# A change to a kernel

A Trainium2 kernel in raw Bass. Each change is traced through the code before it is run; then its result is given, and at the end why.

## The inputs

From the reference program:

~~~python
kernel_name = 'mk_adaln_d1_jaxref_r8_7e6d00'
_drawn_inputs = setup_inputs
def setup_inputs(seed: int=0):
    np.random.seed(seed)
    _w = jnp.asarray
    def _L0_attn_setup():
        import jax, jax.numpy as jnp
        import numpy as np
        B, S, D = (8, 256, 128)
        EPS = 1e-07
        def _loc_weights(steps):
            idx = jnp.arange(steps)
            location = jnp.abs(idx[None, :] - idx[:, None]).astype(jnp.float32)
            lw = 1.0 / (location + EPS) * (location != 0).astype(jnp.float32)
            return lw
        key = jax.random.key(seed)
        kx, kw = jax.random.split(key)
        x = jax.random.normal(kx, (B, S, D), dtype=jnp.float32)
        limit = float(np.sqrt(6.0 / (D + D)))
        W = jax.random.uniform(kw, (D, D), dtype=jnp.float32, minval=-limit, maxval=limit)
        b = jnp.zeros((D,), dtype=jnp.float32)
        return {'x': x, 'W': W, 'b': b}
    _L0_attn_in = _L0_attn_setup()
    def _L0_ffn_setup():
        import jax, jax.numpy as jnp
        import numpy as np
        D_MODEL, D_FF, N_EXPERTS, TOP_K = (128, 512, 8, 2)
        BATCH, SEQ = (2, 256)
        key = jax.random.key(seed)
        ks = jax.random.split(key, 10)
        s = 0.02
        return {'x': jax.random.normal(ks[0], (BATCH, SEQ, D_MODEL), jnp.float32), 'Wg': jax.random.normal(ks[1], (D_MODEL, N_EXPERTS), jnp.float32) * s, 'W1': jax.random.normal(ks[2], (N_EXPERTS, D_MODEL, D_FF), jnp.float32) * s, 'b1': jnp.zeros((N_EXPERTS, D_FF), jnp.float32), 'W2': jax.random.normal(ks[3], (N_EXPERTS, D_FF, D_MODEL), jnp.float32) * s, 'b2': jnp.zeros((N_EXPERTS, D_MODEL), jnp.float32), 'Ws1': jax.random.normal(ks[4], (D_MODEL, D_FF), jnp.float32) * s, 'bs1': jnp.zeros((D_FF,), jnp.float32), 'Ws2': jax.random.normal(ks[5], (D_FF, D_MODEL), jnp.float32) * s, 'bs2': jnp.zeros((D_MODEL,), jnp.float32)}
    _L0_ffn_in = _L0_ffn_setup()
    _L0_c = _w((lambda *s: np.random.randn(*s).astype(np.float32) * 0.05)(8, 128))
    _L0_wmod = _w((lambda *s: np.random.randn(*s).astype(np.float32) * 0.05)(128, 6 * 128) * 128 ** (-0.5))
    _d = {'L0_attn_x': _L0_attn_in['x'], 'L0_attn_W': _L0_attn_in['W'], 'L0_attn_b': _L0_attn_in['b'], 'L0_ffn_Wg': _L0_ffn_in['Wg'], 'L0_ffn_W1': _L0_ffn_in['W1'], 'L0_ffn_b1': _L0_ffn_in['b1'], 'L0_ffn_W2': _L0_ffn_in['W2'], 'L0_ffn_b2': _L0_ffn_in['b2'], 'L0_ffn_Ws1': _L0_ffn_in['Ws1'], 'L0_ffn_bs1': _L0_ffn_in['bs1'], 'L0_ffn_Ws2': _L0_ffn_in['Ws2'], 'L0_ffn_bs2': _L0_ffn_in['bs2'], 'L0_c': _L0_c, 'L0_wmod': _L0_wmod}
    _x0 = _d['L0_attn_x']
    _d['L0_attn_x'] = jax.random.normal(jax.random.fold_in(jax.random.key(seed), 1), (8, 1024, 128), dtype=_x0.dtype)
    del _x0
    return _d
def setup_inputs(seed=0):
    import zlib
    import numpy as np
    out = dict(_drawn_inputs(seed))
    spreads = {'L0_attn_b': (0.0, 0.8),
     'L0_ffn_b1': (0.0, 0.8),
     'L0_ffn_b2': (0.0, 0.462),
     'L0_ffn_bs1': (0.0, 0.8),
     'L0_ffn_bs2': (0.0, 0.336)}
    factors = {'L0_attn_W': 8.0,
     'L0_ffn_Wg': 2.872,
     'L0_ffn_W1': 5.207,
     'L0_ffn_W2': 4.073,
     'L0_ffn_Ws1': 3.706,
     'L0_ffn_Ws2': 2.849}
    for name, (base, spread) in spreads.items():
        noise = np.random.default_rng([zlib.crc32(name.encode()), seed]).standard_normal(out[name].shape)
        drawn = base * np.exp(spread * noise) if base else spread * noise
        out[name] = jnp.asarray(drawn.astype(out[name].dtype))
    for name, factor in factors.items():
        out[name] = (out[name] * factor).astype(out[name].dtype)
    return out
~~~

## The kernel

This version passes the check below. Parts that the changes do not touch are left out, as marked.

~~~python
from contextlib import ExitStack
import numpy as np
import concourse.bass as bass
from concourse import mybir
F32 = mybir.dt.float32
F32R = mybir.dt.float32r
I32 = mybir.dt.int32
U32 = mybir.dt.uint32
ALU = mybir.AluOpType
ACT = mybir.ActivationFunctionType
AX = mybir.AxisListType
P = 128
B, S, D = 8, 1024, 128
G = S // P
T = B * S
E, F = 8, 512
C = F // P
TILE = 512
SMALL = 256
K = TILE // P
REGION = T + SMALL
ROW = D + 2
# ... lines 23 to 25 left out
SPARE = E * REGION
X_ROWS = SPARE + SMALL
# ... lines 28 to 32 left out
EPS_ATT = 1e-7
# ... lines 34 to 53 left out
class Chain:
    def __init__(self, eng, sem, start):
        self.eng, self.sem, self.start, self.n = eng, sem, start, 0
    def __call__(self, ins, wait=True):
        ins.then_inc(self.sem, 1)
        self.n += 1
        if wait:
            self.eng.wait_ge(self.sem, self.now())
    def now(self):
        return self.start + self.n
def adaln_moe(nc, x, c_t, wmod, w_att, b_att, wg, packs, out):
    with ExitStack() as ctx:
        def sb(name, shape, dt=F32):
            return ctx.enter_context(nc.sbuf_tensor(name, shape, dt))
        def ps(name, shape):
            return ctx.enter_context(nc.psum_tensor(name, shape, F32))
        def sem(name):
            return ctx.enter_context(nc.semaphore(name))
        rows_x = nc.dram_tensor("rows_x", [X_ROWS, ROW], F32).ap()
# ... lines 73 to 75 left out
        before = sb("before", [P, P])
# ... lines 77 to 92 left out
        mod = sb("mod", [P, B, 5, D])
# ... lines 94 to 105 left out
        xhat, xhat2 = (rows_all[:, i * S:(i + 1) * S].rearrange("p (g d) -> p g d", g=G) for i in range(2))
        h2_ts = rows_all[:, 2 * S:3 * S]
        row_2 = rows_all[:, 3 * S:3 * S + G * ROW].rearrange("p (g r) -> p g r", g=G)
        w_exp = [w_ring[:, i * PACK:(i + 1) * PACK] for i in range(RING)]
        w_exp += [rows_all[:, i * PACK:(i + 1) * PACK] for i in range(CYCLE - RING)]
        half_sign = xhat2
# ... lines 112 to 121 left out
        row_1 = sb("row_1", [P, G, ROW])
        last_1 = work[:, 4 * S:4 * S + G * ROW].rearrange("p (g r) -> p g r", g=G)
        last_2 = work[:, 4 * S + G * ROW:4 * S + 2 * G * ROW].rearrange("p (g r) -> p g r", g=G)
        logits = sb("logits", [P, G, E])
        top_v = sb("top_v", [P, G, E])
        top_i = sb("top_i", [P, G, E], U32)
        top_f = sb("top_f", [P, G, E])
# ... lines 129 to 140 stand in the diff
        w_first = sb("w_first", [P, G])
        w_second = sb("w_second", [P, G])
        count = sb("count", [P, E])
        rest = sb("rest", [P, E])
        count_i = sb("count_i", [P, E], I32)
        tiles_i = sb("tiles_i", [P, E], I32)
# ... lines 147 to 152 left out
        table_e = sb("table_e", [P, LARGE_TILES, 2], I32)
        table_r = sb("table_r", [P, LARGE_TILES, 2], I32)
        pad_at = sb("pad_at", [P, E], I32)
        small_at = RING * K * ROW
# ... lines 157 to 162 stand in the diff
            tile_x.append(small_rows[i].rearrange("p (k r) -> p k r", r=ROW))
        tags = [sb(f"tags{i}", [P, rows_of(i) // P, 2]) for i in range(CYCLE)]
# ... lines 165 to 213 left out
        score_used = sem("score_used")
        tanh_done = sem("tanh_done")
        exp_done = sem("exp_done")
        prob_ready = sem("prob_ready")
# ... lines 218 to 227 left out
        ln2_h = sem("ln2_h")
        second_rows = sem("second_rows")
        last_second = sem("last_second")
# ... lines 231 to 235 left out
        route_step = sem("route_step")
        chosen_ready = sem("chosen_ready")
        gap_ready = sem("gap_ready")
        gap_exp = sem("gap_exp")
        rank_ps_ready = sem("rank_ps_ready")
# ... lines 241 to 247 stand in the diff
        table_ready = sem("table_ready")
        padded = sem("padded")
# ... lines 250 to 271 left out
        front_stored = sem("front_stored")
        stored = sem("stored")
# ... lines 274 to 280 stand in the diff
        block = ctx.enter_context(nc.Block())
        def wait(eng, on, count):
            if not isinstance(count, int) or count > 0:
                eng.wait_ge(on, count)
        def exists(b):
            return not isinstance(b, int) or 0 <= b < B
# ... lines 287 to 289 left out
        def wait_alone(eng, *waits):
            for on, v in waits:
                if not isinstance(v, int) or v > 0:
                    eng.wait_ge(on, v)
                    eng.sem_inc(places_passed, 1)
        @block.sync
        def _(sp):
            for b in range(B):
                sp.dma_start(res[:, b * G:(b + 1) * G, :].rearrange("p g d -> p (g d)"), x_v[:, b, :]).then_inc(x_in[min(b, 2)], 16)
            sp.dma_start(w_shared[:, :], packs[E]).then_inc(shared_loaded, 16)
            def load_weights(j, pos):
                e = sp.value_load(table_e[0:1, :, :].rearrange("p m o -> p (m o)")[:, bass.ds(j, 1)], min_val=0, max_val=E - 1)
                sp.dma_start(w_exp[pos][:, :], packs[bass.ds(e, 1), :, :].rearrange("e p n -> (e p) n")).then_inc(w_loaded[pos], 16)
            def load_rows(j, pos):
                n = rows_of(pos)
                r = sp.value_load(table_r[0:1, :, :].rearrange("p m o -> p (m o)")[:, bass.ds(j, 1)], min_val=0, max_val=X_ROWS - n)
                sp.dma_start(tile_x[pos][:, :, :].rearrange("p k r -> p (k r)"),
                             rows_x[bass.ds(r, n), :].rearrange("(p k) r -> p (k r)", p=P)).then_inc(x_loaded[pos], 16)
            sp.wait_ge(const_ready, 1)
            sp.dma_start(rows_x[SPARE:X_ROWS, :].rearrange("(p k) r -> p (k r)", p=P),
                         pad_rows[:, :, :].rearrange("p k r -> p (k r)")).then_inc(padded, 16)
            sp.wait_ge(counted, 1)
            for e in range(E):
                at = sp.value_load(pad_at[0:1, e:e + 1], min_val=0, max_val=SPARE - SMALL)
                sp.dma_start(rows_x[bass.ds(at, SMALL), :].rearrange("(p k) r -> p (k r)", p=P),
                             pad_rows[:, :, :].rearrange("p k r -> p (k r)")).then_inc(padded, 16)
            sp.wait_ge(table_ready, 1)
# ... lines 317 to 323 stand in the diff
            for pos in range(RING, CYCLE):
                load_weights(pos, pos)
                load_rows(pos, pos)
            def load(i, pos):
                j = CYCLE * i + pos
                wait_alone(sp, (xt_ps_ready, j - CYCLE + 1), (tagged, j - CYCLE + 1))
                load_rows(j, pos)
                wait_alone(sp, (y_evac, FRONT + j - CYCLE + 1))
                load_weights(j, pos)
            with sp.Fori(1, CYCLES - 1) as i:
# ... lines 334 to 337 left out
            for par in range(RING):
                sp.wait_ge(y_sent[par], sent_in_all(par))
            def load_results(b, half):
                for k in range(2):
                    sp.dma_start(z_half[half][k], z_v[k, bass.ds(b, 1), :, half * TILE:(half + 1) * TILE]
                                 .rearrange("b p n -> (b p) n")).then_inc(z_loaded[half], 16)
            def store(b, half):
                sp.wait_ge(results_added, 2 * b + half + 1 - FRONT)
                sp.wait_ge(fin_ready, 2 * b + half + 1 - FRONT)
                sp.dma_start(out_v[bass.ds(b, 1), :, half * TILE:(half + 1) * TILE].rearrange("b p n -> (b p) n"),
                             res[:, bass.ds(b * G + K * half, K), :].rearrange("p g d -> p (g d)")).then_inc(stored, 16)
# ... lines 349 to 356 left out
            sp.wait_ge(stored, 16 * (SHARED_TILES - FRONT))
        @block.gpsimd
        def _(pool):
# ... lines 360 to 380 left out
            step(nc.gpsimd.memset(h_ones[:, :, :, D:D + 1], 1.0), wait=False)
            pool.wait_ge(const_step, step.now())
# ... lines 383 to 389 stand in the diff
                                allow_small_or_imprecise_dtypes=True), wait=False)
            step(nc.gpsimd.iota(region_at[:, :], pattern=[[REGION, E]], base=0, channel_multiplier=0,
# ... lines 392 to 394 left out
            step(nc.gpsimd.iota(pad_rows[:, :, D:D + 1].bitcast(I32), pattern=[[0, SMALL // P]], base=NOWHERE, channel_multiplier=0))
            nc.gpsimd.tensor_copy(carry[0:1, :], region_at[0:1, :]).then_inc(const_ready, 1)
            def modulation(b0, b1, start):
                pool.wait_ge(mod_evac, 2 * b1)
                step = Chain(pool, mod_step, start)
                for at in (0, 2):
                    shift_, scale = (mod[:, b0:b1, at + i, :] for i in range(2))
                    gate = att_gate[:, b0:b1, :] if at == 0 else mod[:, b0:b1, 4, :]
                    sz = half_sign[:, b0:b1, :]
                    step(nc.gpsimd.tensor_scalar(scale, scale, 1.0, None, ALU.add), wait=False)
# ... lines 405 to 408 left out
                    if at == 0:
                        step(nc.gpsimd.tensor_tensor(scale, scale, gate, ALU.mult), wait=False)
                        step(nc.gpsimd.tensor_tensor(shift_, shift_, gate, ALU.mult))
                return start + step.n
            def gate_rows(b, par):
# ... lines 414 to 416 left out
                scale = mod[:, bass.ds(b, 1), 1, :].to_broadcast([P, G, D])
                shift_ = mod[:, bass.ds(b, 1), 0, :].to_broadcast([P, G, D])
                nc.gpsimd.tensor_tensor(h, xhat[:, :, :], scale, ALU.mult).then_inc(gate_step, 1)
                pool.wait_ge(gate_step, b + 1)
                nc.gpsimd.tensor_tensor(h, h, shift_, ALU.add).then_inc(gated, 1)
# ... lines 422 to 424 left out
                pool.wait_ge(ln2_pool_step, b + 1)
                nc.gpsimd.tensor_tensor(rstd2[:, :], rstd2[:, :], minus_half[:, 0:G], ALU.pow).then_inc(ln2_rstd, 1)
# ... lines 427 to 487 stand in the diff
                for k in range(rows_of(pos) // P):
                    nc.gpsimd.indirect_dma_start(rows_z[:, :], bass.IndirectOffsetOnAxis(ap=tags[pos][:, k, 0:1].bitcast(I32), axis=0),
# ... lines 490 to 498 left out
            def load_front(b, par):
                for k in range(2):
                    nc.gpsimd.dma_start(z_front[par][k], z_v[k, bass.ds(b, 1), :, :].rearrange("b p n -> (b p) n")).then_inc(front_loaded[par], 16)
            def combine_front(b, i, par):
                pool.wait_ge(front_loaded[par], 32 * (i + 1))
                step = Chain(pool, front_step, 3 * b)
                gate = mod[:, bass.ds(b, 1), 4, :].to_broadcast([P, G, D])
# ... lines 506 to 510 left out
                wait_alone(pool, (front_step, step.now()))
# ... lines 512 to 523 left out
        def _(act):
# ... lines 525 to 530 left out
            nc.scalar.activation(silu[:, :], c_sb[:, :], ACT.Exp, scale=-1.0).then_inc(silu_exp, 1)
            act.wait_ge(distance_ready, 1)
            nc.scalar.activation(lw[:, :], lw_mask[:, :], ACT.Abs).then_inc(distance_abs, 1)
            def modulation(n0, n1):
                for n in range(n0, n1):
                    act.wait_ge(mod_ps_ready, n + 1)
                    if n % 2 == 0:
                        nc.scalar.activation(att_gate[:, n // 2, :], value[:, n % 3, 2 * D:3 * D], ACT.Copy)
                        nc.scalar.activation(mod[:, n // 2, 0:2, :].rearrange("p m d -> p (m d)"),
                                             value[:, n % 3, 0:2 * D], ACT.Copy).then_inc(mod_evac, 1)
                    else:
                        nc.scalar.activation(mod[:, n // 2, 2:5, :].rearrange("p m d -> p (m d)"),
                                             value[:, n % 3, 0:3 * D], ACT.Copy).then_inc(mod_evac, 1)
            def normalise(b):
# ... lines 545 to 547 left out
                for g in range(G):
                    at = b * G + g
                    ins = nc.scalar.activation(xhat[:, g, :], res[:, bass.ds(at, 1), :].rearrange("p o d -> p (o d)"), ACT.Identity,
                                               scale=rstd[:, bass.ds(at, 1)], bias=shift[:, bass.ds(at, 1)])
                ins.then_inc(ln1_xhat, 1)
            def transposed(b, par, half, bank=misc[:, :]):
                wait_alone(act, (ht_ps_ready, 2 * b + half + 1))
                at = slice(half * 512, half * 512 + 512)
                nc.scalar.activation(h_f[half], bank, ACT.Identity,
                                     scale=mod_col[:, 2, bass.ds(b, 1)], bias=mod_col[:, 0, bass.ds(b, 1)]).then_inc(ht_ready, 1)
                act.wait_ge(ht_ready, 2 * b + half + 1)
                nc.scalar.activation(h_hi[par][:, at], h_f[half], ACT.Copy).then_inc(h_hi_ready, 1)
# ... lines 560 to 563 left out
            def weights(b, t):
                act.wait_ge(score_used, G * b + t + 1)
                nc.scalar.activation(prob[:, t % 4, :], prob[:, t % 4, :], ACT.Tanh).then_inc(tanh_done, 1)
                act.wait_ge(tanh_done, G * b + t + 1)
# ... lines 568 to 574 stand in the diff
                wait_alone(act, (h2t_ps_ready, 2 * b + half + 1))
                nc.scalar.activation(h2_ts[:, half * 512:half * 512 + 512], bank, ACT.Identity,
                                     scale=mod_col[:, 3, bass.ds(b, 1)], bias=mod_col[:, 1, bass.ds(b, 1)]).then_inc(h2t_staged, 1)
            def keep_h2t(b):
                wait_alone(act, (h2t_staged, 2 * b + 2))
                nc.scalar.activation(h2_t[:, bass.ds(b * S, S)], h2_ts[:, :], ACT.Copy).then_inc(h2t_kept, 1)
# ... lines 581 to 583 left out
            def batch(b, par):
                if exists(b + 1) and not (isinstance(b, int) and b == 0):
                    transposed(b + 1, 1 - par, 0)
                weights(b, 0)
                if isinstance(b, int) and b == 0:
# ... lines 589 to 624 left out
            nc.scalar.activation(watt_hi[:, :], watt_sb[:, :], ACT.Copy).then_inc(watt_hi_ready, 1)
# ... lines 626 to 630 left out
            def split_x(n, par, src):
                wait(act, up_ready, C * (n - 1))
                rows = src.shape[-1]
                nc.scalar.activation(xt_hi[par][:, 0:rows], src, ACT.Copy).then_inc(x_hi_ready, 1)
            def split_w(par, w):
                nc.scalar.activation(w1_hi[par], w[:, 0:F], ACT.Copy).then_inc(w_hi_ready, 1)
# ... lines 637 to 641 left out
            def shared_rows(n):
                return h2_t[:, n * TILE:(n + 1) * TILE]
            act.wait_ge(shared_loaded, 16)
            split_w(0, w_shared)
            split_x(0, 0, shared_rows(0))
            act.wait_ge(score_ready, G * B)
            split_x(1, 1, shared_rows(1))
            gap_exponent(B - 2)
            act.wait_ge(value_step, G * B)
            relu(0, w_shared, 0)
# ... lines 652 to 662 stand in the diff
            keep_h2t(B - 1)
            for n in range(4, FRONT):
                if 5 < n + 1 < FRONT:
                    split_x(n + 1, (n + 1) % 2, shared_rows(n + 1))
# ... lines 667 to 671 left out
            def expert_x(i, pos):
                act.wait_ge(xt_ps_ready, CYCLE * i + pos + 1)
                split_x(FRONT + CYCLE * i + pos, pos % 2, xt_ps[:, 0:rows_of(pos)])
# ... lines 675 to 692 left out
            def split_rows(n, par, tile):
                wait_alone(act, (up_ready, C * (n - 1)))
                nc.scalar.activation(xt_hi[par], h2_t[:, bass.ds(tile * TILE, TILE)], ACT.Copy).then_inc(x_hi_ready, 1)
            def shared(b, half, last=False):
                n = ROW_TILES + 2 * b + half
                relu(n, w_shared, half)
                if not last:
                    split_rows(n + 2, (ROW_TILES + half) % 2, 2 * b + half + 2)
# ... lines 701 to 712 left out
        def _(dve):
            def moments_of(b, st, mom, chain, done, rows):
                step = Chain(dve, chain, b)
                wait_alone(dve, rows, (done, b))
                for g in range(G):
                    ins = nc.vector.bn_stats(st[:, g, :], res[:, bass.ds(b * G + g, 1), :].rearrange("p o d -> p (o d)"))
                step(ins, wait=False)
                wait_alone(dve, (step.sem, step.now()))
                for g in range(G):
                    ins = nc.vector.bn_aggr(mom[:, g, :], st[:, g, :])
                ins.then_inc(done, 1)
# ... lines 724 to 738 left out
            nc.vector.tensor_copy(silu_b[:, :, :], silu[:, :].rearrange("p (b o) -> p b o", o=1).to_broadcast([P, B, P])).then_inc(silu_ready, 1)
# ... lines 740 to 747 left out
            def location_weights(t):
                at = slice((G - 1 - t) * P, (G - t) * P)
                lw_chain(nc.vector.reciprocal(lw[:, at], lw[:, at]))
                lw_chain(nc.vector.scalar_tensor_tensor(out=lw[:, at], in0=lw_mask[:, at], scalar=0.0, in1=lw[:, at], op0=ALU.not_equal, op1=ALU.mult))
            def split_h(b, par, half):
                at = slice(half * 512, half * 512 + 512)
                dve.wait_ge(h_hi_ready, 2 * b + half + 1)
                nc.vector.tensor_tensor(h_lo[par][:, at], h_f[half], h_hi[par][:, at].bitcast(F32), ALU.subtract).then_inc(h_split, 1)
            def split_q(b, par, half, bank=misc[:, :]):
                at = slice(half * 512, half * 512 + 512)
# ... lines 758 to 769 left out
            at = slice((G - 1) * P, (G - 1) * P + S)
# ... lines 771 to 774 left out
            def normalise_2(b, to=xhat2):
                dve.wait_ge(ln2_rstd, b + 1)
                if to is xhat2:
                    wait(dve, ln2_h, b)
                for g in range(G):
                    ins = nc.vector.tensor_scalar(to[:, g, :], res[:, bass.ds(b * G + g, 1), :].rearrange("p o d -> p (o d)"),
                                                  moments2[:, g, 0:1], rstd2[:, g:g + 1], ALU.subtract, ALU.mult)
                ins.then_inc(ln2_xhat, 1)
            def weigh(b, t):
# ... lines 784 to 787 left out
                at = (G - 1 - t) * P
                nc.vector.tensor_tensor(prob[:, t % 4, :].rearrange("p (h n) -> p h n", h=2), score[:, 2 * (t % 2):2 * (t % 2) + 2, :],
                                        lw[:, at:at + S].rearrange("p (h n) -> p h n", h=2), ALU.mult).then_inc(score_used, 1)
            def clear_diagonal(b, t):
                dve.wait_ge(exp_done, G * b + t + 1)
                own = prob[:, t % 4, t * P:(t + 1) * P]
                nc.vector.tensor_tensor(own, own, offdiag[:, :], ALU.mult).then_inc(prob_ready, 1)
            def attend(b):
                dve.wait_ge(value_step, G * b + G)
                step = Chain(dve, att_step, b)
                for i in range(3):
                    n = min(3, G - 3 * i)
                    col = value[:, i, 0:n * (D + 1)].rearrange("p (s d) -> p s d", d=D + 1)[:, :, D]
                    ins = nc.vector.tensor_scalar(den[:, 3 * i:3 * i + n], col, EPS_ATT, None, ALU.add)
                step(ins)
                nc.vector.reciprocal(rden[:, :], den[:, :]).then_inc(rden_ready, 1)
                dve.wait_ge(rden_ready, b + 1)
                for s in range(G):
                    r = res[:, bass.ds(b * G + s, 1), :].rearrange("p o d -> p (o d)")
                    ins = nc.vector.scalar_tensor_tensor(out=r, in0=value_at(s), scalar=rden[:, s:s + 1], in1=r, op0=ALU.mult, op1=ALU.add)
                ins.then_inc(value_used, 1)
            def choose(b):
                dve.wait_ge(logits_ps_ready, b + 1)
                step = Chain(dve, route_step, ROUTE * b)
                nc.vector.tensor_copy(logits[:, :, :].rearrange("p g e -> p (g e)"), misc[:, 0:G * E]).then_inc(logits_ready, 1)
                wait_alone(dve, (logits_ready, b + 1))
                for g in range(G):
                    ins = nc.vector.max(top_v[:, g, :], logits[:, g, :])
                step(ins, wait=False)
                wait_alone(dve, (step.sem, step.now()))
                for g in range(G):
# ... lines 819 to 833 stand in the diff
            def take_ranks(b):
                dve.wait_ge(rank_ps_ready, b + 1)
# ... lines 836 to 843 stand in the diff
                step(nc.vector.tensor_tensor(hot_1[:, :, :], hot_1[:, :, :], place[:, :, :], ALU.mult), wait=False)
                step(nc.vector.tensor_tensor(hot_2[:, :, :], hot_2[:, :, :], place[:, :, :], ALU.mult))
                step(nc.vector.tensor_reduce(slot_f[:, 0, :], hot_1[:, :, :], AX.X, ALU.add), wait=False)
                step(nc.vector.tensor_reduce(slot_f[:, 1, :], hot_2[:, :, :], AX.X, ALU.add))
                dve.wait_ge(gap_exp, b + 1)
                step(nc.vector.tensor_scalar(gap_1[:, :], gap_e[:, :], 1.0, None, ALU.add))
# ... lines 850 to 856 stand in the diff
                step(nc.vector.tensor_scalar(other_rows[:, :, D].bitcast(I32), token_no[:, :], float(T), None, ALU.add))
                nc.vector.tensor_scalar(token_no[:, :], token_no[:, :], float(S), None, ALU.add).then_inc(slots_ready, 1)
                dve.wait_ge(slots_ready, b + 1)
                assert CHOOSE + step.n == ROUTE, step.n
            def split_x(n, par, src):
                dve.wait_ge(x_hi_ready, n + 1)
                rows = src.shape[-1]
                nc.vector.tensor_tensor(xt_lo[par][:, 0:rows], src, xt_hi[par][:, 0:rows].bitcast(F32), ALU.subtract).then_inc(x_split, 1)
            def split_w(m, par, w):
                dve.wait_ge(w_hi_ready, m + 1)
# ... lines 867 to 899 stand in the diff
                weigh(b, 5)
# ... lines 901 to 937 stand in the diff
                dve.wait_ge(ln2_h, B - 1)
                step(nc.vector.tensor_tensor(xhat[:, :, :], xhat[:, :, :], scale, ALU.mult))
                nc.vector.tensor_tensor(last_1[:, :, 0:D], xhat[:, :, :], shift_, ALU.add).then_inc(ln2_h, 1)
                nc.vector.tensor_tensor(last_2[:, :, 0:D], xhat[:, :, :], shift_, ALU.add).then_inc(last_second, 1)
            batches(dve, batch)
            def shared(n):
                par, half = n % 2, n % 2
                dve.wait_ge(down_ready, n + 1)
                step = Chain(dve, y_step, 2 * n)
                bias = w_shared[:, B2_AT:PACK].rearrange("p (o d) -> p o d", o=1).to_broadcast([P, K, D])
                step(nc.vector.tensor_tensor(tile_y[par][:, :, :], yacc[par].rearrange("p (k d) -> p k d", k=K), bias, ALU.add))
                gate = mod[:, n // 2:n // 2 + 1, 4, :].to_broadcast([P, K, D])
# ... lines 950 to 967 stand in the diff
            shared(2)
            dve.wait_ge(total_ps_ready, 1)
# ... lines 970 to 976 stand in the diff
            def tiles_up_to(kind, rows, size, rounding):
                step(nc.vector.tensor_scalar(count_i[:, :], rows[:, :], float(rounding), None, ALU.add))
                step(nc.vector.tensor_scalar(tiles_i[:, :], count_i[:, :], size.bit_length() - 1, None, ALU.arith_shift_right))
                sum_of = [sums[:, kind, i, :] for i in range(4)]
                step(nc.vector.tensor_copy(sum_of[0][:, own], tiles_i[:, :]))
                for i in range(3):
                    by = slice(E // 2 - 2 ** i, E // 2 + E - 2 ** i)
                    step(nc.vector.tensor_tensor(sum_of[i + 1][:, own], sum_of[i][:, own], sum_of[i][:, by], ALU.add))
                return sum_of[3]
            def fill_table(kind, ends, size, limit):
# ... lines 987 to 989 left out
                ends_b = ends[:, own].rearrange("p (o e) -> p o e", o=1).to_broadcast([P, LARGE_TILES, E])
                step_b = row_step[:, :].rearrange("p (o e) -> p o e", o=1).to_broadcast([P, LARGE_TILES, E])
# ... lines 992 to 1000 left out
            step(nc.vector.tensor_scalar(ends[:, own], ends[:, own], float(LARGE_TILES), None, ALU.min), wait=False)
# ... lines 1002 to 1036 left out
            def weigh_expert(i, pos):
# ... lines 1038 to 1040 left out
                for k in range(groups):
                    ins = nc.vector.tensor_scalar(tile_y[par][:, k, :], tile_y[par][:, k, :], tags[pos][:, k, 1:2], None, ALU.mult)
                ins.then_inc(y_ready, 1)
# ... lines 1044 to 1069 left out
            def evacuate(b, half):
# ... lines 1071 to 1076 left out
                wait(dve, results_added, 2 * b + half + 1 - FRONT if not isinstance(b, int) or 2 * b + half > FRONT else 0)
# ... lines 1078 to 1115 left out
        def _(pe):
            pe.wait_ge(cond_loaded, 32)
            pe.wait_ge(silu_ready, 1)
            for i, m in enumerate((0, 3, 1, 4)):
                ins = nc.tensor.matmul(misc[:, i * B:(i + 1) * B], wmod_sb[:, m * D:(m + 1) * D], silu[:, :], start=True, stop=True)
            ins.then_inc(col_ps_ready, 1)
# ... lines 1122 to 1129 left out
            def misc_rows(src, half, bank=misc):
                for k in range(4):
                    ins = nc.tensor.transpose(bank[:, k * P:(k + 1) * P], src[:, 4 * half + k, :], ident[:, :])
# ... lines 1133 to 1145 left out
            def queries(b, par, half, bank=misc):
# ... lines 1147 to 1149 left out
                at = slice(half * 512, half * 512 + 512)
                product(bank[:, :], (watt_hi[:, :], watt_lo[:, :]), (h_hi[par][:, at], h_lo[par][:, at])).then_inc(qt_ps_ready, 1)
            def scores(b, par, t):
                if t == 0:
                    pe.wait_ge(qt_ready, 2 * b + 2)
                wait(pe, score_used, G * b + t - 1)
                keys = slice(t * P, (t + 1) * P)
                for half in range(2):
                    at = slice(half * 512, half * 512 + 512)
                    ins = product(score[:, 2 * (t % 2) + half, :], (h_hi[par][:, keys], h_lo[par][:, keys]), (q_hi[par][:, at], q_lo[par][:, at]))
                ins.then_inc(score_ready, 1)
            def values(b, par, t):
                pe.wait_ge(prob_ready, G * b + t + 1)
# ... lines 1163 to 1165 left out
                for s in range(G):
                    c0 = (s % 3) * (D + 1)
                    ins = nc.tensor.matmul(value[:, s // 3, c0:c0 + D + 1], prob[:, t % 4, s * P:(s + 1) * P], h_ones[:, par, t, :],
                                           start=(t == 0 and s % 3 == 0), stop=(t == G - 1), skip_group_check=True)
                ins.then_inc(value_step, 1)
# ... lines 1171 to 1175 left out
            def gate_logits(b):
                pe.wait_ge(h2t_staged, 2 * b + 2)
                for g in range(G):
                    ins = nc.tensor.matmul(misc[:, g * E:(g + 1) * E], h2_ts[:, g * P:(g + 1) * P], wg_sb[:, :], start=True, stop=True)
                ins.then_inc(logits_ps_ready, 1)
# ... lines 1181 to 1243 left out
            def up(n, m, x_par, w_par, rows=TILE, first=False):
                pe.wait_ge(w_split, m + 1)
                pe.wait_ge(x_split, n + 1)
                for c in range(C):
                    if not first:
                        pe.wait_ge(hidden_ready, C * (n - 1) + c + 1)
                    at = slice(c * P, (c + 1) * P)
                    product(score[:, c, 0:rows], (w1_hi[w_par][:, at], w1_lo[w_par][:, at]),
                            (xt_hi[x_par][:, 0:rows], xt_lo[x_par][:, 0:rows])).then_inc(up_ready, 1)
            def down(n, w, par, rows=TILE, first=False):
                if not first:
                    pe.wait_ge(y_evac, n - 1)
                for c in range(C):
                    pe.wait_ge(hidden_ready, C * n + c + 1)
                    for k in range(rows // P):
                        ins = nc.tensor.matmul(yacc[par][:, k * D:(k + 1) * D], hidden[par][:, c, k * P:(k + 1) * P],
                                               w[:, W2_AT + c * D:W2_AT + (c + 1) * D],
                                               start=(c == 0 and k == 0), stop=(c == C - 1), skip_group_check=True)
                ins.then_inc(down_ready, 1)
            pe.wait_ge(h2t_kept, FRONT // 2)
            pe.wait_ge(shared_loaded, 16)
            pe.wait_ge(score_used, G * B)
            def shared_up(n):
                up(n, 0, n % 2, 0, first=(n == 0))
            def shared_down(n):
                down(n, w_shared, n % 2, first=(n < 2))
            shared_up(0)
            shared_up(1)
            ranks(B - 2)
# ... lines 1273 to 1282 stand in the diff
            ranks(B - 1)
            shared_up(4)
# ... lines 1285 to 1288 left out
            shared_up(5)
            for n in range(6, FRONT):
                shared_up(n)
                shared_down(n - 1)
            pe.wait_ge(counted, 1)
            def transpose_rows(i, pos, first=False):
# ... lines 1295 to 1297 left out
                for k in range(rows_of(pos) // P):
                    ins = nc.tensor.transpose(xt_ps[:, k * P:(k + 1) * P], tile_x[pos][:, k, 0:D], ident[:, :])
                ins.then_inc(xt_ps_ready, 1)
# ... lines 1301 to 1358 left out
~~~

## The check

Each version is built for the chip and then run in the instruction-level simulator with its race detector on. The run must end, and the outputs must be finite and agree with the reference within bounds. A version can fail by a data race, a semaphore race, a deadlock, NaN or inf, wrong values, a read of memory that it has not written, or a refusal by the build. The simulator fills memory that was never written with NaN and refuses most reads of bytes that still belong to an earlier tile.

## Change 1, to the kernel above

~~~diff
--- before.py
+++ after.py
@@ -129,12 +129,12 @@
         hot_1 = sb("hot_1", [P, G, E])
         hot_2 = sb("hot_2", [P, G, E])
         chosen = sb("chosen", [P, G, E])
-        earlier = sb("earlier", [P, G + 1, E])
+        prefix = [sb(f"prefix{i}", [P, G // 2 + G, E]) for i in range(3)]
+        earlier = prefix[2][:, G // 2 - 1:G // 2 + G, :]
         carry = sb("carry", [P, E])
         place = sb("place", [P, G, E])
         slot_f = sb("slot_f", [P, 2, G])
-        slot = sb("slot", [P, 2, G], I32)
-        last_slot = sb("last_slot", [P, 2, G], I32)
+        slot = [sb(f"slot{i}", [P, 2, G], I32) for i in range(2)]
         gap = sb("gap", [P, G])
         gap_e = sb("gap_e", [P, G])
         gap_1 = sb("gap_1", [P, G])
@@ -157,6 +157,7 @@
         row_1_flat = row_1[:, :, :].rearrange("p g r -> p (g r)")
         small_rows = [lw[:, small_at:small_at + SMALL // P * ROW]]
         small_rows += [row_1_flat[:, i * SMALL // P * ROW:(i + 1) * SMALL // P * ROW] for i in range(2)]
+        rows_1, rows_2 = (row_1, last_1), (row_2, last_2)
         tile_x = []
         for i in range(RING):
             tile_x.append(lw[:, i * K * ROW:(i + 1) * K * ROW].rearrange("p (k r) -> p k r", r=ROW))
@@ -241,7 +242,7 @@
         rank_used = sem("rank_used")
         carried = sem("carried")
         slots_ready = sem("slots_ready")
-        scattered = sem("scattered")
+        scattered = [sem(f"scattered{i}") for i in range(2)]
         total_ps_ready = sem("total_ps_ready")
         table_step = sem("table_step")
         counted = sem("counted")
@@ -274,7 +275,7 @@
         x_v = x.rearrange("(b p g) d -> p b (g d)", b=B, p=P, g=G)
         out_v = out.rearrange("(b p g) d -> b p (g d)", b=B, p=P, g=G)
         z_v = rows_z.rearrange("(k b p g) d -> k b p (g d)", k=2, b=B, p=P, g=G)
-        ROUTE, CHOOSE = 25, 13
+        ROUTE, CHOOSE = 20, 8
         z_half = [[hidden[2][:, 2 * i + k, :] for k in range(2)] for i in range(2)]
         z_front = [[xhat[:, :, :].rearrange("p g d -> p (g d)"), xhat2[:, :, :].rearrange("p g d -> p (g d)")],
                    [r[:, :, :].rearrange("p g r -> p (g r)")[:, 0:G * D] for r in (row_1, row_2)]]
@@ -317,7 +318,8 @@
             for pos in range(RING):
                 load_weights(pos, pos)
             sp.wait_ge(padded, 16 * (E + 1))
-            sp.wait_ge(scattered, 16 * 2 * G * B)
+            for par in range(2):
+                sp.wait_ge(scattered[par], 16 * 2 * G * B // 2)
             sp.wait_ge(h2t_kept, B)
             for pos in range(RING):
                 load_rows(pos, pos)
@@ -383,7 +385,8 @@
             rstd_1(0, 1)
             step(nc.gpsimd.memset(carry[:, :], 0.0), wait=False)
             step(nc.gpsimd.memset(sums[:, :, :, :], 0.0), wait=False)
-            step(nc.gpsimd.memset(earlier[:, 0, :], 0.0), wait=False)
+            for sums_of in prefix:
+                step(nc.gpsimd.memset(sums_of[:, 0:G // 2, :], 0.0), wait=False)
             step(nc.gpsimd.iota(expert_no[:, :, :], pattern=[[0, G], [1, E]], base=0, channel_multiplier=0,
                                 allow_small_or_imprecise_dtypes=True), wait=False)
             step(nc.gpsimd.iota(token_no[:, :], pattern=[[1, G]], base=0, channel_multiplier=G,
@@ -427,61 +430,63 @@
             def expert_rows(b):
                 pool.wait_ge(ln2_xhat, b + 1)
                 pool.wait_ge(h2t_ps_ready, 2 * b + 2)
-                wait(pool, scattered, 16 * 2 * G * b)
-                wait(pool, second_rows, b)
-                scale = mod[:, bass.ds(b, 1), 3, :].to_broadcast([P, G, D])
-                shift_ = mod[:, bass.ds(b, 1), 2, :].to_broadcast([P, G, D])
+                wait(pool, scattered[b % 2], 16 * 2 * G * (b // 2))
+                wait(pool, second_rows, b - 1)
+                scale = mod[:, b:b + 1, 3, :].to_broadcast([P, G, D])
+                shift_ = mod[:, b:b + 1, 2, :].to_broadcast([P, G, D])
                 nc.gpsimd.tensor_tensor(xhat2[:, :, :], xhat2[:, :, :], scale, ALU.mult).then_inc(ln2_mod_step, 1)
                 pool.wait_ge(ln2_mod_step, b + 1)
-                nc.gpsimd.tensor_tensor(row_1[:, :, 0:D], xhat2[:, :, :], shift_, ALU.add).then_inc(ln2_h, 1)
-            def scatter(k, g0, g1, both_rows=(row_1, row_2), slot=slot):
-                for g in range(g0, g1):
-                    nc.gpsimd.indirect_dma_start(rows_x[:, :], bass.IndirectOffsetOnAxis(ap=slot[:, k, g:g + 1], axis=0),
-                                                 both_rows[k][:, g, :], None).then_inc(scattered, 16)
-            def scatter_first(b):
-                wait_alone(pool, (slots_ready, b + 1))
-                scatter(0, 0, G // 2)
-                pool.wait_ge(score_used, G * (b + 3))
-                scatter(0, G // 2, G)
-            def scatter_second(b, half):
-                if half == 0:
-                    wait_alone(pool, (second_rows, b + 1))
-                scatter(1, half * G // 2, (half + 1) * G // 2)
-            def scatter_all(b, both_rows, slot, second, copies):
-                wait_alone(pool, (slots_ready, b + 1))
-                scatter(0, 0, G, both_rows, slot)
-                wait_alone(pool, (second, copies))
-                scatter(1, 0, G, both_rows, slot)
+                nc.gpsimd.tensor_tensor(rows_1[b % 2][:, :, 0:D], xhat2[:, :, :], shift_, ALU.add).then_inc(ln2_h, 1)
+            def scatter(b, m):
+                k, g = m // G, m % G
+                nc.gpsimd.indirect_dma_start(rows_x[:, :], bass.IndirectOffsetOnAxis(ap=slot[b % 2][:, k, g:g + 1], axis=0),
+                                             (rows_1, rows_2)[k][b % 2][:, g, :], None).then_inc(scattered[b % 2], 16)
+            def scatter_step(b, m, at):
+                pool.wait_ge(score_used, at + 1)
+                scatter(b, m)
+                if b % 2:
+                    pool.wait_ge(prob_ready, at)
+                scatter(b, m + 1)
+            LATE = 3
             def batch(b, par):
-                if exists(b - 3):
-                    scatter_second(b - 3, 0)
+                if exists(b - 2):
+                    expert_rows(b - 2)
                 if exists(b + 1):
                     gate_rows(b + 1, 1 - par)
-                if exists(b - 3):
-                    scatter_second(b - 3, 1)
-                if isinstance(b, int) and b == 0:
+                if b == 0:
                     rstd_1(2, 3)
                     modulation(2, B, done)
                     rstd_1(3, AHEAD)
-                if exists(b - 2):
-                    expert_rows(b - 2)
+                if exists(b - 3):
+                    for i in range(LATE):
+                        scatter_step(b - 3, 2 * (G - LATE + i), G * b + 1 + i)
                 if exists(b - 1):
                     rstd_2(b - 1)
-                if isinstance(b, int) and b == 1:
+                if b == 1:
                     rstd_1(AHEAD, B)
                 if exists(b - 2):
-                    scatter_first(b - 2)
+                    wait_alone(pool, (slots_ready, b - 1))
+                    for i in range(G - LATE):
+                        if 2 * i == G:
+                            wait_alone(pool, (second_rows, b - 1))
+                        scatter_step(b - 2, 2 * i, G * b + LATE + i)
             rstd_1(1, 2)
             done = modulation(0, 1, 0)
             gate_rows(0, 0)
             done = modulation(1, 2, done)
             batches(pool, batch)
-            scatter_second(B - 3, 0)
+            expert_rows(B - 2)
+            for i in range(LATE):
+                scatter(B - 3, 2 * (G - LATE + i))
+                scatter(B - 3, 2 * (G - LATE + i) + 1)
             rstd_2(B - 1)
-            scatter_second(B - 3, 1)
-            expert_rows(B - 2)
-            scatter_all(B - 2, (row_1, row_2), slot, second_rows, B - 1)
-            scatter_all(B - 1, (last_1, last_2), last_slot, last_second, 1)
+            for b, second, copies in ((B - 2, second_rows, B - 1), (B - 1, last_second, 1)):
+                wait_alone(pool, (slots_ready, b + 1))
+                for m in range(G):
+                    scatter(b, m)
+                wait_alone(pool, (second, copies))
+                for m in range(G, 2 * G):
+                    scatter(b, m)
             def send(i, pos):
                 par = pos % RING
                 wait_alone(pool, (y_ready, CYCLE * i + pos + 1))
@@ -568,7 +573,7 @@
                 nc.scalar.activation(prob[:, t % 4, :], prob[:, t % 4, :], ACT.Exp).then_inc(exp_done, 1)
             def second_copy(b):
                 act.wait_ge(ln2_h, b + 1)
-                nc.scalar.activation(row_2[:, :, 0:D], row_1[:, :, 0:D], ACT.Copy).then_inc(second_rows, 1)
+                nc.scalar.activation(rows_2[b % 2][:, :, 0:D], rows_1[b % 2][:, :, 0:D], ACT.Copy).then_inc(second_rows, 1)
             def stage_h2t(b, half, bank=misc[:, :]):
                 wait(act, logits_ps_ready, b)
                 wait(act, h2t_kept, b)
@@ -652,11 +657,11 @@
             split_x(2, 0, shared_rows(2))
             relu(1, w_shared, 1)
             split_x(3, 1, shared_rows(3))
+            second_copy(B - 2)
             stage_h2t(B - 1, 0)
             stage_h2t(B - 1, 1, xt_ps)
             relu(2, w_shared, 0)
             split_x(4, 0, shared_rows(4))
-            second_copy(B - 2)
             relu(3, w_shared, 1)
             split_x(5, 1, shared_rows(5))
             gap_exponent(B - 1)
@@ -819,15 +824,19 @@
                     ins = nc.vector.max_index(top_i[:, g, :], top_v[:, g, :], logits[:, g, :])
                 step(ins, wait=False)
                 nc.vector.tensor_tensor(gap[:, :], top_v[:, :, 1], top_v[:, :, 0], ALU.subtract).then_inc(gap_ready, 1)
-                dve.wait_ge(route_step, ROUTE * b + step.n)
+                return step
+            def count_chosen(b, step):
+                dve.wait_ge(route_step, step.now())
                 step(nc.vector.tensor_copy(top_f[:, :, :], top_i[:, :, :]))
                 step(nc.vector.tensor_tensor(hot_1[:, :, :], expert_no[:, :, :], top_f[:, :, 0:1].to_broadcast([P, G, E]), ALU.is_equal), wait=False)
                 step(nc.vector.tensor_tensor(hot_2[:, :, :], expert_no[:, :, :], top_f[:, :, 1:2].to_broadcast([P, G, E]), ALU.is_equal))
-                step(nc.vector.tensor_tensor(chosen[:, :, :], hot_1[:, :, :], hot_2[:, :, :], ALU.add))
+                own = slice(G // 2, G // 2 + G)
+                step(nc.vector.tensor_tensor(prefix[0][:, own, :], hot_1[:, :, :], hot_2[:, :, :], ALU.add))
                 wait(dve, rank_ps_ready, b)
-                for g in range(G):
-                    ins = nc.vector.tensor_tensor(earlier[:, g + 1, :], earlier[:, g, :], chosen[:, g, :], ALU.add)
-                    if g < G - 1:
+                for i in range(3):
+                    to, by = prefix[1 - i % 2] if i < 2 else prefix[2], slice(G // 2 - 2 ** i, G // 2 + G - 2 ** i)
+                    ins = nc.vector.tensor_tensor(to[:, own, :], prefix[i % 2][:, own, :], prefix[i % 2][:, by, :], ALU.add)
+                    if i < 2:
                         step(ins)
                 ins.then_inc(chosen_ready, 1)
                 assert step.n == CHOOSE, step.n
@@ -836,8 +845,8 @@
                 rank = misc[:, 0:E].rearrange("p (o e) -> p o e", o=1).to_broadcast([P, G, E])
                 nc.vector.tensor_tensor(place[:, :, :], earlier[:, 0:G, :], rank, ALU.add).then_inc(rank_used, 1)
                 nc.vector.tensor_tensor(carry[:, :], carry[:, :], earlier[:, G, :], ALU.add).then_inc(carried, 1)
-            def assign(b, both_rows=(row_1, row_2), slot=slot):
-                first_rows, other_rows = both_rows
+            def assign(b):
+                first_rows, other_rows = rows_1[b % 2], rows_2[b % 2]
                 step = Chain(dve, route_step, ROUTE * b + CHOOSE)
                 dve.wait_ge(rank_used, b + 1)
                 dve.wait_ge(carried, b + 1)
@@ -850,7 +859,7 @@
                 step(nc.vector.reciprocal(w_first[:, :], gap_1[:, :]))
                 step(nc.vector.tensor_tensor(w_second[:, :], w_first[:, :], gap_e[:, :], ALU.mult))
                 dve.wait_ge(ln2_h, b + 1)
-                step(nc.vector.tensor_copy(slot[:, :, :], slot_f[:, :, :]), wait=False)
+                step(nc.vector.tensor_copy(slot[b % 2][:, :, :], slot_f[:, :, :]), wait=False)
                 step(nc.vector.tensor_copy(first_rows[:, :, D + 1], w_first[:, :]), wait=False)
                 step(nc.vector.tensor_copy(other_rows[:, :, D + 1], w_second[:, :]), wait=False)
                 step(nc.vector.tensor_copy(first_rows[:, :, D].bitcast(I32), token_no[:, :]), wait=False)
@@ -867,33 +876,37 @@
                 nc.vector.tensor_tensor(w1_lo[par], w[:, 0:F], w1_hi[par].bitcast(F32), ALU.subtract).then_inc(w_split, 1)
             def batch(b, par):
                 weigh(b, 0)
-                if isinstance(b, int) and b == 0:
+                if exists(b - 2):
+                    count_chosen(b - 2, route_chain[b - 2])
+                if b == 0:
                     moments_1(2)
-                if isinstance(b, int) and b == 1:
+                if b == 1:
                     moments_1(AHEAD)
                 weigh(b, 1)
-                if exists(b - 2):
-                    take_ranks(b - 2)
                 if exists(b - 1):
                     attend(b - 1)
                 clear_diagonal(b, 0)
+                if exists(b - 2):
+                    take_ranks(b - 2)
                 weigh(b, 2)
                 if exists(b + 1):
                     split_h(b + 1, 1 - par, 0)
+                clear_diagonal(b, 1)
                 weigh(b, 3)
-                clear_diagonal(b, 1)
                 if exists(b + 1):
                     split_h(b + 1, 1 - par, 1)
                 if exists(b - 1):
                     moments_2(b - 1)
                 if exists(b + 1):
                     split_q(b + 1, 1 - par, 0)
-                if isinstance(b, int) and b == 0:
+                if b == 0:
                     moments_1(3)
-                if isinstance(b, int) and b == 1:
+                if b == 1:
                     moments_1(AHEAD + 1)
                 clear_diagonal(b, 2)
                 weigh(b, 4)
+                if exists(b - 2):
+                    assign(b - 2)
                 if exists(b + 1):
                     split_q(b + 1, 1 - par, 1)
                 clear_diagonal(b, 3)
@@ -901,37 +914,35 @@
                 clear_diagonal(b, 4)
                 if exists(b - 1):
                     normalise_2(b - 1)
-                if isinstance(b, int) and b == 0:
+                if b == 0:
                     moments_1(4)
-                if isinstance(b, int) and b == 1:
+                if b == 1:
                     moments_1(AHEAD + 2)
-                if exists(b - 2):
-                    assign(b - 2)
-                if isinstance(b, int) and b == 0:
+                if b == 0:
                     shift_1(2, 3)
-                if isinstance(b, int) and b == 1:
+                if b == 1:
                     shift_1(3, AHEAD)
                 weigh(b, 6)
                 clear_diagonal(b, 5)
                 weigh(b, 7)
                 clear_diagonal(b, 6)
-                if isinstance(b, int) and b == 1:
+                if b == 1:
                     shift_1(AHEAD, B)
+                clear_diagonal(b, G - 1)
                 if not exists(b + 1):
-                    clear_diagonal(b, G - 1)
                     split_w(0, 0, w_shared)
                     split_x(0, 0, shared_rows(0))
                     split_x(1, 1, shared_rows(1))
                 if exists(b - 1):
-                    choose(b - 1)
-                if exists(b + 1):
-                    clear_diagonal(b, G - 1)
+                    route_chain[b - 1] = choose(b - 1)
+            route_chain = {}
             def shared_rows(n):
                 return h2_t[:, n * TILE:(n + 1) * TILE]
             def last_rows():
                 dve.wait_ge(ln2_xhat, B)
                 dve.wait_ge(h2t_ps_ready, 2 * B)
                 dve.wait_ge(score_ready, G * B)
+                dve.wait_ge(scattered[1], 16 * 2 * G * (B // 2 - 1))
                 step = Chain(dve, last_step, 0)
                 scale = mod[:, B - 1:B, 3, :].to_broadcast([P, G, D])
                 shift_ = mod[:, B - 1:B, 2, :].to_broadcast([P, G, D])
@@ -950,18 +961,19 @@
                 step(nc.vector.tensor_tensor(tile_y[par][:, :, :], tile_y[par][:, :, :], gate, ALU.mult))
                 r = res[:, (n // 2) * G + K * half:(n // 2) * G + K * half + K, :]
                 nc.vector.tensor_tensor(r, r, tile_y[par][:, :, :], ALU.add).then_inc(y_evac, 1)
+            count_chosen(B - 2, route_chain[B - 2])
             attend(B - 1)
             take_ranks(B - 2)
             moments_2(B - 1)
-            split_x(2, 0, shared_rows(2))
-            shared(0)
+            assign(B - 2)
             dve.wait_ge(gated, B)
             dve.wait_ge(ht_ps_ready, 2 * B)
             normalise_2(B - 1, xhat)
+            split_x(2, 0, shared_rows(2))
+            shared(0)
             split_x(3, 1, shared_rows(3))
-            assign(B - 2)
             last_rows()
-            choose(B - 1)
+            count_chosen(B - 1, choose(B - 1))
             split_x(4, 0, shared_rows(4))
             shared(1)
             take_ranks(B - 1)
@@ -970,7 +982,7 @@
             step = Chain(dve, table_step, 0)
             step(nc.vector.tensor_tensor(count[:, :], misc[:, 0:E], region_at[:, :], ALU.subtract))
             nc.vector.tensor_tensor(pad_at[:, :], count[:, :], region_at[:, :], ALU.add).then_inc(counted, 1)
-            assign(B - 1, (last_1, last_2), last_slot)
+            assign(B - 1)
             split_x(5, 1, shared_rows(5))
             shared(3)
             own, before_ = slice(E // 2, E // 2 + E), slice(E // 2 - 1, E // 2 + E - 1)
@@ -1273,10 +1285,10 @@
             pe.wait_ge(value_used, B)
             shared_down(0)
             shared_down(1)
-            shared_up(2)
             pe.wait_ge(rank_used, B - 1)
             transpose_h2(B - 1, 0, misc, xhat)
             transpose_h2(B - 1, 1, xt_ps, xhat)
+            shared_up(2)
             gate_logits(B - 1)
             shared_up(3)
             shared_down(2)
~~~

### Trace

1. The diff, hunk by hunk.
- `prefix` (3 × [P,12,8]) replaces the storage of `earlier`, now a view of `prefix[2]` rows 3..11. `slot` becomes two buffers and `last_slot` goes.
- `rows_1, rows_2` pair `row_1`/`last_1` and `row_2`/`last_2` by batch parity.
- `scattered` becomes two semaphores. `ROUTE, CHOOSE` go from 25, 13 to 20, 8.
- SP waits on both scatter semaphores. Pool zeroes the three pads.
- Pool: `expert_rows` comes first in a batch. Scatters are issued in pairs, paced by `score_used` and `prob_ready`.
- ACT: `second_copy` writes by parity, and `second_copy(B - 2)` moves before `stage_h2t(B - 1, 0)`.
- DVE: `choose` is split, the running sum becomes a doubling scan, `take_ranks` and `assign` move, and the tail is reordered.
- PE: `shared_up(2)` follows the two last `transpose_h2`.

2. Scan. G//2 = 4, so `own` = 4..11.
- i=0 writes `prefix[1]` from `prefix[0]` rows 4..11 and 3..10. i=1 writes `prefix[0]` from `prefix[1]` rows 4..11 and 2..9. i=2 writes `prefix[2]` from `prefix[0]` rows 4..11 and 0..7.
- The offsets are 1, 2 and 4, which give an inclusive sum over 8 groups. Rows 0..3 of each buffer are zeroed by `sums_of[:, 0:G // 2, :]`, and nothing writes them later.
- `earlier[:, 0, :]` is row 3 = 0, and `earlier[:, G, :]` is row 11 = the total. Neither write of i=0 or i=1 lands on its own source.

3. Step counts.
- `choose` makes 2 steps: max and max_index. `count_chosen` makes top_f 3, hot_1 4, hot_2 5, sum 6, and scan steps 7 and 8, so `CHOOSE` = 8.
- The old version had 6 + 7 = 13. `assign` kept 25 - 13 = 12 steps, and 8 + 12 = 20 = `ROUTE`.
- Chain starts: `assign(b-2)` ends at 20(b-1), then `choose(b-1)` begins at 20(b-1). In the tail, `count_chosen(6)`, `assign(6)`, `choose(7)`, `count_chosen(7)` and `assign(7)` run in that order. The values only rise.

4. Can the scan overwrite a total that PE still reads? `wait(dve, rank_ps_ready, b)` stands before the first write of `prefix[2]`. The write of `prefix[0]` before it touches no row of `earlier`. The body of `ranks` is left out. If it read `chosen`, which nothing writes now, it would meet unwritten memory. The shared `rank` row added to `earlier` in `take_ranks` points to a matmul on the total row instead.

5. Scatter coverage. In Pool batch b, `G - LATE` = 5 pairs send m = 0..9 of batch b-2. In the next batch, m = 10..15 go out.
- At i=4, m=8 is the first second-choice scatter, and `wait_alone(pool, (second_rows, b - 1))` precedes it.
- Each batch makes 16 scatters of 16, or 256. Each parity has 4 batches, or 1024, which equals SP's `16 * 2 * G * B // 2`.

6. Reuse of rows. `expert_rows(2)` waits for `scattered[0]` at 256, and batch 0 is the only batch on that semaphore then. `expert_rows(6)` waits for 768, with batches 0, 2 and 4 issued. Since only full sums are awaited, the DMA page's warning about partial counts is met.
- `assign(b)` waits for `ln2_h` at b+1 before it writes `slot[b % 2]` and the tag columns, so it inherits that order. `second_copy` does likewise.
- `last_rows` waits for `scattered[1]` at 16·16·3 = 768. Batch 7 goes out only after `slots_ready` 8.

7. Relaxed wait. `wait(pool, second_rows, b - 1)` leaves copy b-1 possibly unfinished. That copy reads the other parity. Copy b-2, the same parity, is covered.

8. Is `last_1` free for batches 1, 3 and 5? It is `work[:, 4*S : 4*S+1040]`, and `last_2` follows to 6176. Formerly both were written only after `dve.wait_ge(score_ready, G * B)`.
- That wait suggests that some operand of `scores` may lie there. If so, Pool's write in batch 3 would race with PE.
- Another reading is as consistent with the sizes: three `hidden` buffers of 2048 take 6144 words, and `last_1` begins exactly after `hidden[0]` and `hidden[1]`. `relu(0)` waits for `value_step`, which fits if `hidden[0]` lies over `prob`.
- The views of `work` are left out, so this stays open and is the largest risk.

9. Pacing for deadlock. The late step of batch b at i=2 waits for `score_used` 8b+4, and for odd b-3 also `prob_ready` 8b+3.
- DVE reaches `clear_diagonal(b, 2)` through `split_h`, `moments_2` and `split_q`, which need `gate_rows(b)`. Pool issued that earlier.
- `rstd_2(b-1)` follows, and `normalise_2(b-1)` comes only after `clear_diagonal(b, 4)`.
- The last early pair waits for `score_used` 8b+8. Weighing batch b to t=7 needs `assign(b-2)`, which needs `ln2_h` b-1 from `expert_rows(b-2)`, now first in Pool's batch.

10. Moving `expert_rows(b-2)` ahead of `gate_rows(b+1)`. It needs `ln2_xhat` b-1 and `h2t_ps_ready` 2b-2. DVE's `choose(b-2)` at the end of batch b-1 already needs the logits from those transposes, so nothing from `gate_rows(b+1)` is required. The place of `ranks`, `gap_exponent` and `second_copy` inside the PE and ACT batches is left out; `attend` now precedes `take_ranks`.

11. Are the parity subscripts legal? `slot[b % 2]` and `route_chain[b - 2]` need a Python `b`. `batches` is left out, but only three lines fit there, as for a plain unrolled loop.

12. Tail. DVE runs `count_chosen(6)`, `attend(7)`, `take_ranks(6)`, `moments_2(7)`, `assign(6)` and `normalise_2(7, xhat)`.
- PE's `ranks(6)` comes after `shared_up(1)`, which needs ACT's `relu(0)`. `shared_down(0)` and `shared_down(1)` need `relu(0)` and `relu(1)`.
- The transposes wait for `ln2_xhat` 8. Pool gives `rstd_2(7)` after the scatters of batch 5, with no wait on PE.
- ACT's `second_copy(6)` needs `ln2_h` 7 from `expert_rows(6)`, issued before that. `stage_h2t(7)` then meets the transposes.
- `shared_up(2)` needs `split_x(2)`, which follows `normalise_2`. `gate_logits(7)` follows, and `choose(7)` comes after `last_rows`. No cycle appears.

13. `misc` in the tail. `pe.wait_ge(rank_used, B - 1)` still stands before `transpose_h2(B - 1, 0, misc, xhat)`, so the read of the ranks ends first.

14. Weighing. Every printed count, parity and reuse order holds. The riskiest new access is Pool's write of `last_1` for odd batches. Its reuse is closed by `wait(pool, scattered[b % 2], 16 * 2 * G * (b // 2))`, while its sharing with attention buffers is not visible. A race there would be the first fault if it exists. The forecast leans narrowly to a pass.

Verdict before the run: it passes the check (chance of passing: 57 in 100).

### Result

The version passed the check. It also gave the right result on a Trainium2 chip.

## Why change 1 passed

A near version failed with a semaphore race:

~~~text
SemaphoreRace: Pool (I-1142) waits for semaphore $169 scattered >= 256, which can be met by Pool (I-1025) (incremented it to 16), Pool (I-1028) (incremented it to 32), Pool (I-1032) (incremented it to 48), Pool (I-1035) (incremented it to 64), Pool (I-1039) (incremented it to 80), Pool (I-1042) (incremented it to 96), Pool (I-1046) (incremented it to 112), Pool (I-1049) (incremented it to 128), Pool (I-1055) (incremented it to 144), Pool (I-1058) (incremented it to 160), Pool (I-1072) (incremented it to 176), Pool (I-1075) (incremented it to 192), Pool (I-1079) (incremented it to 208), Pool (I-1082) (incremented it to 224), Pool (I-1086) (incremented it to 240), Pool (I-1089) (incremented it [cut]
~~~

From that version to this one:

~~~diff
--- before.py
+++ after.py
@@ -243,5 +243,5 @@
         carried = sem("carried")
         slots_ready = sem("slots_ready")
-        scattered = sem("scattered")
+        scattered = [sem(f"scattered{i}") for i in range(2)]
         total_ps_ready = sem("total_ps_ready")
         table_step = sem("table_step")
@@ -319,5 +319,6 @@
                 load_weights(pos, pos)
             sp.wait_ge(padded, 16 * (E + 1))
-            sp.wait_ge(scattered, 16 * 2 * G * B)
+            for par in range(2):
+                sp.wait_ge(scattered[par], 16 * 2 * G * B // 2)
             sp.wait_ge(h2t_kept, B)
             for pos in range(RING):
@@ -430,5 +431,5 @@
                 pool.wait_ge(ln2_xhat, b + 1)
                 pool.wait_ge(h2t_ps_ready, 2 * b + 2)
-                wait(pool, scattered, 16 * 2 * G * (b - 1))
+                wait(pool, scattered[b % 2], 16 * 2 * G * (b // 2))
                 wait(pool, second_rows, b - 1)
                 scale = mod[:, b:b + 1, 3, :].to_broadcast([P, G, D])
@@ -440,5 +441,5 @@
                 k, g = m // G, m % G
                 nc.gpsimd.indirect_dma_start(rows_x[:, :], bass.IndirectOffsetOnAxis(ap=slot[b % 2][:, k, g:g + 1], axis=0),
-                                             (rows_1, rows_2)[k][b % 2][:, g, :], None).then_inc(scattered, 16)
+                                             (rows_1, rows_2)[k][b % 2][:, g, :], None).then_inc(scattered[b % 2], 16)
             def scatter_step(b, m, at):
                 pool.wait_ge(score_used, at + 1)
@@ -942,4 +943,5 @@
                 dve.wait_ge(h2t_ps_ready, 2 * B)
                 dve.wait_ge(score_ready, G * B)
+                dve.wait_ge(scattered[1], 16 * 2 * G * (B // 2 - 1))
                 step = Chain(dve, last_step, 0)
                 scale = mod[:, B - 1:B, 3, :].to_broadcast([P, G, D])
~~~

The most fragile place is reuse of a row buffer while the other parity's scatters are in flight. Pool's queue gives `expert_rows(2)` at the head of batch 4. By then 16 scatters of batch 0 and 10 of batch 1 are issued, 26 in all.

The near version put all of them on one semaphore and waited for `16 * 2 * G * (b - 1)`, which is 256 at b = 2. The 26 can add up to 416, so batch 1's increments could fill in for a missing one of batch 0. The message names that wait, `scattered >= 256`. Its list is cut, so the surplus increments are not seen.

With `scattered[b % 2]`, only batch 0's 16 scatters can raise `scattered[0]` before that wait, and 256 is their full sum. `expert_rows(6)` waits for 768, the full sum of batches 0, 2 and 4.

DVE's write of `last_1` and `last_2` for batch 7 has its own line, `dve.wait_ge(scattered[1], 16 * 2 * G * (B // 2 - 1))`, again 768, covering batches 1, 3 and 5. The near version had no such wait there, and its last Pool wait reached only 1280, five batches' worth; no run shows that gap alone.

The rule comes from the DMA skill page: increments of DMAs in flight together on one semaphore do not show which has landed. The message applies it.

The trace in hindsight. The forecast was right. Step 6 decided it: full sums per parity, 256 and 768, with no later scatter of that parity issued. Its numbers, and those of steps 3, 5 and 9, recount correctly.

Step 12 is false in "with no wait on PE": the tail's `expert_rows(B - 2)` stands before `rstd_2(B - 1)` and waits for `h2t_ps_ready` at 14, which PE raises. Those transposes belong to batch 6, so no cycle follows.

Step 4 on the body of `ranks`, step 8 on the views of `work`, step 10 on the PE and ACT placement and step 11 on `batches` rested on left-out lines. The pass shows no race and no unwritten read there in the simulator.

To carry over. When double buffering lets a second batch's DMAs start before the first batch's are awaited, list every DMA already issued on the awaited semaphore. The wait is sound if its value is the full sum of all of them, and if every increment that it does not count is ordered after the wait or after those that it counts; check each engine that reuses the buffer.
